# A change to a kernel

A Trainium2 kernel in raw Bass. Each change is traced through the code before it is run; then its result is given, and at the end why.

## The kernel

This version passes the check below. Parts that the changes do not touch are left out, as marked.

~~~python
from contextlib import ExitStack
import numpy as np
import concourse.bass as bass
from concourse import mybir
ALU = mybir.AluOpType
ACT = mybir.ActivationFunctionType
AX = mybir.AxisListType.X
F32 = mybir.dt.float32
BF16 = mybir.dt.bfloat16
U32 = mybir.dt.uint32
I32 = mybir.dt.int32
SEQS, T, D = 16, 512, 128
TAPS = 4
PAD = TAPS - 1
P = 128
NT = T // P
PAIR = (0, 1)
H = 16
DH = D // H
HG = 4
LAT = 32
HD1 = 64
NE1, HID = 32, 64
NE2 = 8
DI, NH3, HP3 = 256, 4, 64
NEG = -1e30
LAYERS = 8
GROUPS, CHOICES = 2, 2
SLOTS_OF_SEQ = CHOICES * NT * GROUPS
BLOCK = 2 * P
BLOCKS = SEQS * T * CHOICES // BLOCK + NE1
REGION = BLOCK + SEQS * T
SPARE = CHOICES * NT * len(PAIR) * P
# ... lines 34 to 40 stand in the diff
        def sb(name, shape, dt=F32):
            return ctx.enter_context(nc.sbuf_tensor(name, shape, dt))
        def pair_sb(name, shape, dt=F32):
            return [sb(f"{name}{q}", shape, dt) for q in PAIR]
        resident = [name for name in dram if name not in SETUP_ONLY + EXPERTS_ONLY]
        W = {name: sb("w_" + name, list(dram[name].shape), dram[name].dtype)[:] for name in resident}
        absorbed_q = sb("absorbed_q", [P, HG, P])
        absorbed_o = sb("absorbed_o", [P, HG, P])
        neg_a = sb("neg_a", [P, NH3])
        one_minus_mu = sb("one_minus_mu", [P, 2])
        minus_half = sb("minus_half", [P, NT])
        taps_in = sb("taps_in", [P, TAPS, 4 * P])
        X = pair_sb("x", [P, NT, D])
        A = pair_sb("a", [P, NT, D])
        B = pair_sb("b", [P, NT, D])
        HR = pair_sb("hres", [P, NT, D])
        F = pair_sb("f", [P, PAD + T])
# ... lines 58 to 60 left out
        SSQ = pair_sb("ssq", [P, NT])
        RS = pair_sb("rs", [P, NT])
        VE = pair_sb("ve", [P, NT])
# ... lines 64 to 67 left out
        back = sb("back", [P, len(PAIR), 2 * SLOTS_OF_SEQ])
# ... lines 69 to 74 left out
        def cut(q, at, *shape):
            n = int(np.prod(shape))
            assert at + n <= 7168
            v = arena[q][:, at:at + n]
            names = " ".join("abc"[:len(shape)])
            kw = {k: s for k, s in zip("abc", shape)}
            return v.rearrange(f"p ({names}) -> p {names}", **kw) if len(shape) > 1 else v
        twin = [ctx.enter_context(nc.psum_tensor(f"twin{i}", [P, 2, 512], F32)) for i in range(4)]
        bank = [twin[i // 2][:, i % 2] for i in range(8)]
        def pb(q, b):
            return bank[4 * q + b]
        def pb3(q, b, n=4):
            return bank[4 * q + b].rearrange("p (t d) -> p t d", t=n)
# ... lines 88 to 198 left out
        mo_fb = [cut(q, 2656, 2, T) for q in PAIR]
# ... lines 200 to 202 left out
        ma_xd = [cut(q, 3584, NT, DI) for q in PAIR]
        ma_z = [cut(q, 4608, NT, DI) for q in PAIR]
# ... lines 205 to 215 stand in the diff
        ex_out = [cut(0, 4096 + T * i, T) for i in range(3)]
        ex_w = [cut(1, 4096 + T * i, 2, 2 * P) for i in range(3)]
# ... lines 218 to 222 left out
        ex_back = flat[:, 1280:1792].rearrange("p (s c) -> p s c", s=SEQS)
# ... lines 224 to 227 left out
        ex_delta = flat[:, 2832:2896].rearrange("p (g e) -> p g e", g=GROUPS)
        ex_found = flat[:, 2896:2912]
# ... lines 230 to 236 stand in the diff
            nc.vector.sem_clear(range(numbers[0], numbers[-1] + 1))
            nc.all_engine_barrier()
# ... lines 239 to 248 left out
        def fetch_rows(pool, sg, numbers):
            for m in numbers:
                q, n = divmod(m, SLOTS_OF_SEQ)
                pool.indirect_dma_start(got[q][:, n], None, sorted_y,
                                        bass.IndirectOffsetOnAxis(ap=back[:, q, n:n + 1].bitcast(U32), axis=0)
                                        ).then_inc(sg["m_got"], 16)
        for first, last in PARTS:
            if first == L1_EXPERTS + 1:
                sg = Signals()
                with nc.Block(no_gpsimd_drain=True) as block:
                    @block.sync
# ... lines 260 to 265 stand in the diff
                        sp.wait_ge(sg["e_starts_out"], 16)
                        sp.dma_start(start_row, starts.rearrange("p v -> (p v)").unsqueeze(0)
                                     ).then_inc(sg["e_start_row"], 16)
                        sp.wait_ge(sg["e_start_row"], 16)
                        sp.wait_ge(sg["m_sent"], 16 * 2 * SLOTS_OF_SEQ)
                        sp.wait_ge(setup["fronts_clear"], 16 * GROUPS)
                        of_block = [sp.alloc_register(f"start_of_block{i}") for i in range(4)]
                        for u in range(UNITS + STORE_LAG):
                            v = u - STORE_LAG
                            if v >= 0:
                                sp.wait_ge(sg["e_y"], v + 1)
# ... lines 277 to 279 left out
                            if u < UNITS:
                                sp.load(of_block, start_row[0:1, 4 * u:4 * (u + 1)])
                                if u >= AHEAD:
                                    sp.wait_ge(sg["e_turn"], u - AHEAD + 1)
# ... lines 284 to 288 left out
                                                 ).then_inc(sg[f"e_in{u % AHEAD}"], 16)
                        for i in range(3):
# ... lines 291 to 299 stand in the diff
                        pool.wait_ge(sg["m_sent"], 16 * 2 * SLOTS_OF_SEQ)
# ... lines 301 to 375 left out
                    def _(dve):
                        chain = [0]
                        def done(ins):
                            chain[0] += 1
                            ins.then_inc(sg["dve_order"], 1)
                            dve.wait_ge(sg["dve_order"], chain[0])
# ... lines 382 to 429 left out
                        for u in range(UNITS + 1):
# ... lines 431 to 437 left out
                            if u >= 1:
# ... lines 439 to 442 left out
                                dve.tensor_copy(ex_out[v % 3].rearrange("p (b c) -> p b c", b=2),
# ... lines 444 to 458 stand in the diff
                                sp.wait_ge(sg["m_x"], q + 1)
                                dst = kept_x[bass.ds(pair, 1), q].rearrange("b (t p) d -> p (b t) d", p=P)
                                sp.dma_start(dst, X[q][:]).then_inc(sg["m_kept"], 16)
                            for q in PAIR:
                                sp.wait_ge(sg["m_routed"], q + 1)
                                dst = routes[bass.ds(pair, 1), q].rearrange("b p c -> p (b c)")
                                sp.dma_start(dst, routed[:, q]).then_inc(sg["m_kept"], 16)
# ... lines 466 to 472 stand in the diff
                            for g in range(HG):
                                for s, rows4 in enumerate((at_k4, at_q4)):
                                    if (q, g, s) == (0, 0, 1):
                                        continue
                                    if g == 0:
                                        sp.wait_ge(sg["l2_roped"], 2 * q + s + 1)
                                    if (q, g, s) == (0, 1, 1):
                                        sp.wait_ge(sg["l2_roped"], 2)
                                    for j in range(HG):
# ... lines 482 to 492 stand in the diff
                        def mask(tag, c, u):
# ... lines 494 to 506 left out
                        def l1_masks():
# ... lines 508 to 510 left out
                            def split(c):
# ... lines 512 to 517 left out
                                pool.tensor_tensor(rest[0], value, parts[:, :, :, 0],
                                                   ALU.subtract).then_inc(sg["l1_part"], 1)
# ... lines 520 to 522 left out
                                pool.tensor_tensor(rest[1], rest[0], parts[:, :, :, 1],
                                                   ALU.subtract).then_inc(sg["l1_part"], 1)
                                pool.wait_ge(sg["l1_part"], 5 * c + 4)
                                pool.tensor_copy(parts[:, :, :, 2], rest[1]).then_inc(sg["l1_part"], 1)
                            for c in range(-2, QUARTETS + 1):
# ... lines 528 to 545 stand in the diff
                                        pool.tensor_scalar(VE[q][:], MV[q][:, :, 1], 1.0, kind[1], ALU.mult,
# ... lines 547 to 551 left out
                                    pool.tensor_tensor(RS[q][:], VE[q][:], minus_half[:],
                                                       ALU.pow).then_inc(sg["rstd_ready"], 1)
# ... lines 554 to 556 left out
                            if layer == L1_ATTENTION:
                                pool.wait_ge(sg["m_sent"], 16 * 2 * SLOTS_OF_SEQ)
# ... lines 559 to 566 stand in the diff
                    @block.vector
                    def _(dve):
# ... lines 569 to 571 left out
                        def done(ins):
                            chain[0] += 1
                            ins.then_inc(sg["dve_order"], 1)
                            dve.wait_ge(sg["dve_order"], chain[0])
                        def rstd():
                            norm[0] += 1
                            dve.wait_ge(sg["rstd_ready"], norm[0])
# ... lines 579 to 594 left out
                        def rms_stats(q, src, sq):
                            done(dve.tensor_tensor(sq, src, src, ALU.mult))
                            dve.tensor_reduce(SSQ[q][:], sq, AX, ALU.add).then_inc(sg["stats_ready"], 1)
                        def rms_apply(q, src, dst, ready):
                            rstd()
                            for t in range(NT):
                                i = dve.tensor_scalar(dst[:, t], src[:, t], RS[q][:, t:t + 1], None, ALU.mult)
                            i.then_inc(sg[ready], 1)
# ... lines 603 to 859 left out
                        def l2_attention():
                            for q in PAIR:
                                add_experts(q)
# ... lines 863 to 868 stand in the diff
                                    dve.scalar_tensor_tensor(at_kq[q][s], pb(q, s), W[bias], W["l2_rope_k"], ALU.add,
# ... lines 870 to 872 left out
                                va = at_va[q][:, :, 0:H * (DH + 1)].rearrange("p t (h c) -> p t h c", h=H)
                                dve.tensor_tensor(va[:, :, :, 0:DH], pb3(q, 2).rearrange("p t (h c) -> p t h c", h=H),
# ... lines 875 to 894 stand in the diff
                                layernorm_apply(q, "n_a")
                            def find(q):
                                lg = mo_lg[q][:, 0:NT, 0:NE2]
# ... lines 898 to 920 left out
                            def experts(q, numbers):
                                for e in numbers:
                                    gated_input(q, e, NE2 * q + e, "n", NE2 * q + e - 1)
# ... lines 924 to 940 left out
                        def l3_mamba():
# ... lines 942 to 1016 left out
                            for q in PAIR:
                                done(dve.tensor_tensor(ma_y[q], ma_y[q], ma_z[q], ALU.mult))
                                done(dve.tensor_tensor(ma_xd[q], ma_y[q], ma_y[q], ALU.mult))
                                dve.tensor_reduce(SSQ[q][:], ma_xd[q], AX, ALU.add).then_inc(sg["stats_ready"], 1)
                                done(dve.tensor_tensor(X[q][:], X[q][:], A[q][:], ALU.add))
                            for q in PAIR:
                                rms_apply(q, ma_y[q], ma_y[q], "l3_y")
                            for q in PAIR:
# ... lines 1025 to 1069 stand in the diff
                                dve.wait_ge(sg["f_gate_mm"], q + 1)
                                done(dve.tensor_tensor(lg, pb(q, 1)[:, 0:NT * NE2].rearrange("p (t e) -> p t e", t=NT),
                                                       W["l3f_bg"].unsqueeze(1).broadcast_to([P, NT, NE2]), ALU.add))
                                done(dve.tensor_reduce(red, lg, AX, ALU.max))
                                dve.tensor_tensor(lg, lg, red.unsqueeze(2).broadcast_to([P, NT, NE2]),
                                                  ALU.subtract).then_inc(sg["f_gate"], 1)
                            def gate_weights(q):
                                lg = mo_lg[q][:, 0:NT, 0:NE2]
                                red = mo_w[q][:, 0, 0:NT]
                                dve.wait_ge(sg["f_gexp"], q + 1)
                                done(dve.tensor_reduce(red, lg, AX, ALU.add))
                                done(dve.reciprocal(red, red))
# ... lines 1082 to 1118 stand in the diff
                        top = [0]
                        def to_f(q, wait, n, ready, scale=1.0, b=0):
                            act.wait_ge(sg[wait], n)
                            act.activation(F[q][:, PAD:], pb(q, b), ACT.Copy, scale=scale).then_inc(sg[ready], 1)
# ... lines 1123 to 1245 left out
                        def l2_attention():
# ... lines 1247 to 1255 left out
                            to_f(1, "l2_turn", 2, "l2_f", b=3)
                            act.wait_ge(sg["l2_roped"], 2)
                            for j in range(HG):
# ... lines 1259 to 1266 stand in the diff
                                           ACT.Copy).then_inc(sg[tag + "_ct"], 1)
                        def l2_moe():
# ... lines 1269 to 1273 left out
                        def l3_mamba():
# ... lines 1275 to 1282 left out
                            for q in PAIR:
# ... lines 1284 to 1295 left out
                                act.activation(sm[:, 9], sm[:, 6], ACT.Exp).then_inc(sg["l3_edec"], 1)
                            n = 0
                            for t in range(NT):
                                for q in PAIR:
# ... lines 1300 to 1302 left out
                                    act.activation(PR[q][:], pb(q, 0), ACT.Exp).then_inc(sg["l3_decay"], 1)
                                    n += 1
                            for q in PAIR:
                                for c in range(2):
# ... lines 1307 to 1331 stand in the diff
                        def turn(q, src, wait, n, ready, b=0):
# ... lines 1333 to 1336 left out
                        def tokens_by(q, b, w, width):
                            for t in range(NT):
                                i = pe.matmul(pb(q, b)[:, t * width:(t + 1) * width],
                                              F[q][:, PAD + t * P:PAD + (t + 1) * P], w, start=True, stop=True)
                            return i
# ... lines 1342 to 1711 left out
                        def l2_attention():
# ... lines 1713 to 1728 left out
                            for q in PAIR:
                                pe.wait_ge(sg["l2_y"], 2 * HG)
                                for t in range(NT):
                                    for j in range(HG):
                                        i = pe.matmul(pb3(q, 1)[:, t], at_y[q][j][:, t * P:(t + 1) * P],
# ... lines 1734 to 1739 stand in the diff
                                    pe.wait_ge(sg[tag + "_fb"], NE2 * q + e - 1)
# ... lines 1741 to 1743 left out
                            if e >= 1:
                                pe.wait_ge(sg[tag + "_fb"], NE2 * q + e)
# ... lines 1746 to 1767 left out
                        def l3_mamba():
# ... lines 1769 to 1852 left out
                            for q in PAIR:
                                pe.wait_ge(sg["l3_yt"], 2 * (q + 1))
                                for t in range(NT):
                                    for c in range(2):
# ... lines 1857 to 1863 stand in the diff
                                pe.wait_ge(sg["f_f"], q + 1)
                                pe.matmul(pb(q, 0)[0:64], W["l3f_wd"], F[q][:, PAD:], start=True,
                                          stop=True).then_inc(sg["f_down_mm"], 1)
                                tokens_by(q, 1, W["l3f_wq"], D).then_inc(sg["f_q_mm"], 1)
                                pe.wait_ge(sg["f_dt"], q + 1)
                                for t in range(NT):
                                    o = pb3(q, 2 + t // 2, 2)[:, t % 2]
                                    pe.matmul(o, ht_dt[q][0:64, t * P:(t + 1) * P], W["l3f_wup"], start=True, stop=False,
# ... lines 1872 to 1905 stand in the diff
TILES_OF = ((3,), (2,), (1, 0))
# ... lines 1907 to 1947 left out
    first = NE1 * REGION + P * (n // GROUPS)[None, :] + i[:, None]
# ... lines 1949 to 1954 left out
def kernel(**inputs):
# ... lines 1956 to 2023 left out
    dram = {k: nc.dram_tensor(k, v.shape, mybir.dt.from_np(v.dtype), kind="ExternalInput").ap() for k, v in a.items()}
    x = np.ascontiguousarray(g["L0_attn_x"]).reshape(SEQS // 2, 2, T, D)
    x_in = nc.dram_tensor("x_in", x.shape, F32, kind="ExternalInput").ap()
# ... lines 2027 to 2035 stand in the diff
    return run(nc, [a], core_ids=[0]).results[0]["x_out"].reshape(SEQS, T, D)
~~~

## The check

Each version is built for the chip and then run in the instruction-level simulator with its race detector on. The run must end, and the outputs must be finite and agree with the reference within bounds. A version can fail by a data race, a semaphore race, a deadlock, NaN or inf, wrong values, a read of memory that it has not written, or a refusal by the build. The simulator fills memory that was never written with NaN and refuses most reads of bytes that still belong to an earlier tile. The race detector takes semaphore waits and drains, with what follows from them, as order. Queue order serves between TensorE's matmuls and transposes, except in the row-tile case below; on another engine it does not order a compute instruction's write after an earlier compute instruction's read, whatever the distance. It also counts as data races, when nothing orders them, two engines on one PSUM bank and 32-partition quadrant, reads included; two matmuls from different row tiles of one tiling mode into one bank and quadrant; and two Pool instructions in which different Q7 cores both read or both write the same 16 partitions, the cores being counted from each operand's start partition. A wait on an engine's compute instruction covers its earlier compute instructions. Most reads of SBUF or PSUM bytes last written under another tensor's name are refused, padding included.

## Change 1, to the kernel above

~~~diff
--- before.py
+++ after.py
@@ -34,7 +34,7 @@
 UNITS = BLOCKS
 AHEAD = 6
 STORE_LAG = 9
-PARTS = ((0, 4), (4, 8))
+PARTS = ((0, 4), (4, 8), (8, 9))
 L1_ATTENTION, L1_EXPERTS, L2_ATTENTION = 2, 3, 4
 def program(nc, dram, x_in, out, sorted_x, sorted_y, kept_x, routes, returns, starts):
     with ExitStack() as ctx:
@@ -205,11 +205,18 @@
         ma_y = [cut(q, 5632, NT, DI) for q in PAIR]
         ma_sm = [cut(q, 6656, 16, 16) for q in PAIR]
         ma_tmp = [cut(q, 6912, DI) for q in PAIR]
-        ht_q = [cut(q, 0, NT, D) for q in PAIR]
-        ht_pr = [cut(q, 512, 2048) for q in PAIR]
-        ht_sc = [cut(q, 2560, NT, H, H) for q in PAIR]
-        ht_o = [cut(q, 3584, NT, D) for q in PAIR]
-        ht_sm = [cut(q, 4096, 2, NT * H) for q in PAIR]
+        spent = W["mo_wgu"]
+        ht_q = [W["l0_wo4"], absorbed_q[:]]
+        ht_o = ht_q
+        ht_kv = [W["l0_cs_feat"].rearrange("p s (u c) -> p (s u) c", u=2),
+                 spent[:, 7168:8192].rearrange("p (t c) -> p t c", t=NT)]
+        ht_sc = [spent[:, 1024 * q:1024 * (q + 1)].rearrange("p (t h g) -> p t h g", t=NT, h=H) for q in PAIR]
+        ht_pr = [spent[:, 2048 * (i + 1):2048 * (i + 2)] for i in range(2)]
+        ht_sm = [spent[:, 6144 + 128 * q:6272 + 128 * q].rearrange("p (s c) -> p s c", s=2) for q in PAIR]
+        ht_norm = [spent[:, 6400 + 12 * q:6412 + 12 * q].rearrange("p (s t) -> p s t", s=3) for q in PAIR]
+        ht_f = [absorbed_o[:].rearrange("p g d -> p (g d)"), spent[:, 6424:6936]]
+        ht_x = [W["l0_w1"].rearrange("p (t d) -> p t d", t=NT), W["l0_w2"]]
+        ht_res = [W["l0_wk4"], W["l0_wq4"]]
         ht_dt = [cut(q, 4224, T) for q in PAIR]
         ex_in = [t[q][:].rearrange("p t d -> p (t d)") for t in (A, B, HR) for q in PAIR]
         ex_wd = [cut(g, 0, NE1 * P) for g in range(GROUPS)]
@@ -230,7 +237,7 @@
         ident, ident_b = W["ident"], W["ident_b"]
         LN = ("ln", 1e-5)
         norms_of_layer = [[LN, ("rms", 1e-6, D), ("rms", 1e-6, D)], [LN], [LN], [LN], [LN], [LN],
-                          [LN, ("rms", 1e-5, D), ("rms", 1e-5, DI)], [LN, ("rms", 1e-6, D), ("rms", 1e-6, D)]]
+                          [LN, ("rms", 1e-5, D), ("rms", 1e-5, DI)], [LN, ("rms", 1e-6, D)]]
         def clear_signals():
             numbers = sorted(s.num for s in pool_of_signals)
             assert numbers == list(range(numbers[0], numbers[-1] + 1)), numbers
@@ -260,6 +267,7 @@
                     def _(sp):
                         for g in range(GROUPS):
                             sp.dma_start(ex_wd[g], dram["mo_wd2"][:, g]).then_inc(sg["e_wd"], 16)
+                        sp.dma_start(kept_x[SEQS // 2], kept_x[0]).then_inc(sg["e_first_x"], 16)
                         sp.dma_start(ex_routes, routes.rearrange("b q p c -> p (b q) c")).then_inc(sg["e_routes"], 16)
                         sp.wait_ge(sg["e_starts"], 1)
                         sp.dma_start(starts, ex_start_i[0:BLOCKS]).then_inc(sg["e_starts_out"], 16)
@@ -291,9 +299,11 @@
                             sp.wait_ge(sg[f"e_stored{i}"], 16 * (UNITS // 3))
                         sp.dma_start(returns[0:SEQS // 2].rearrange("b p c -> p b c"),
                                      ex_back.rearrange("p (b q) c -> p b (q c)", q=2)).then_inc(sg["e_returns"], 16)
-                        sp.dma_start(returns[SEQS // 2], ex_back[:, 0:2].rearrange("p q c -> p (q c)")
-                                     ).then_inc(sg["e_returns"], 16)
-                        sp.wait_ge(sg["e_returns"], 32)
+                        for n in range(2):
+                            sp.dma_start(returns[SEQS // 2 + n], ex_back[:, 2 * n:2 * (n + 1)].rearrange("p q c -> p (q c)")
+                                         ).then_inc(sg["e_returns"], 16)
+                        sp.wait_ge(sg["e_returns"], 48)
+                        sp.wait_ge(sg["e_first_x"], 16)
                     @block.gpsimd
                     def _(pool):
                         send_rows(pool, sg)
@@ -444,15 +454,16 @@
                                                 twin[2 + v % 2][:, :, 0:2 * D]).then_inc(sg["e_y"], 1)
                             if u % 5 == 4 and u // 5 < SEQS:
                                 find_returns(u // 5)
-                        dve.tensor_copy(back[:], ex_back[:, 0:2]).then_inc(sg["e_first_back"], 1)
+                        dve.tensor_copy(back[:], ex_back[:, 2:4]).then_inc(sg["e_first_back"], 1)
                 clear_signals()
-            with nc.Fori(0, SEQS // 2) as pair:
+            with nc.Fori(0, SEQS // 2 if first < LAYERS else 1) as pair:
                 sg = Signals()
                 with nc.Block(no_gpsimd_drain=True) as block:
                     @block.sync
                     def _(sp):
-                        for q in PAIR:
-                            src = (x_in if first == 0 else kept_x)[bass.ds(pair, 1), q].rearrange("b (t p) d -> p (b t) d", p=P)
+                        for q in PAIR if first < LAYERS else ():
+                            src = (x_in[bass.ds(pair, 1), q] if first == 0 else kept_x[bass.ds(pair + 1, 1), q]
+                                   ).rearrange("b (t p) d -> p (b t) d", p=P)
                             sp.dma_start(X[q][:], src).then_inc(sg[f"x_loaded{q}"], 16)
                         if first <= L1_EXPERTS < last:
                             for q in PAIR:
@@ -466,7 +477,7 @@
                             sp.wait_ge(sg["m_kept"], 16 * 2 * len(PAIR))
                         if first == L1_EXPERTS + 1:
                             sp.wait_ge(sg["m_added"], len(PAIR))
-                            sp.dma_start(back[:].rearrange("p q c -> p (q c)"), returns[bass.ds(pair + 1, 1)].rearrange(
+                            sp.dma_start(back[:].rearrange("p q c -> p (q c)"), returns[bass.ds(pair + 2, 1)].rearrange(
                                 "b p c -> p (b c)")).then_inc(sg["m_back"], 16)
                         for q in PAIR if first <= L2_ATTENTION < last else ():
                             sp.wait_ge(sg[f"l2_rows_clear{q}"], 2)
@@ -482,11 +493,11 @@
                                         h = HG * g + j
                                         sp.dma_start(rows4[q][LAT * j:LAT * j + DH, g], at_kq[q][s][DH * h:DH * (h + 1)]
                                                      ).then_inc(sg[f"l2_rows{q}{g}"], 16)
-                        for q in PAIR if last == LAYERS else ():
+                        for q in PAIR if last >= LAYERS else ():
                             dst = out[bass.ds(pair, 1), q].rearrange("b (t p) d -> p (b t) d", p=P)
                             sp.wait_ge(sg["layers_done"], q + 1)
-                            sp.dma_start(dst, X[q][:]).then_inc(sg["x_stored"], 16)
-                        if last == LAYERS:
+                            sp.dma_start(dst, ht_x[q]).then_inc(sg["x_stored"], 16)
+                        if last >= LAYERS:
                             sp.wait_ge(sg["x_stored"], 32)
                     @block.gpsimd
                     def _(pool):
@@ -528,18 +539,57 @@
                                 split(c + 1)
                                 for u in range(STEPS_OF):
                                     mask("l1", c, u)
-                        def l2_masks():
+                        def product(m):
+                            phase, q, t = m // (2 * NT), m // NT % 2, m % NT
+                            if m >= 2:
+                                pool.wait_ge(sg["f_read"], m - 1)
+                            kv = ht_kv[q][:, t]
+                            if phase == 0:
+                                pr = ht_pr[m % 2].rearrange("p (h g d) -> p h g d", h=H, g=H)
+                                left = ht_q[q][:, t].rearrange("p (h d) -> p h d", h=H).unsqueeze(2)
+                                right = kv[:, 0:D].rearrange("p (g d) -> p g d", g=H).unsqueeze(1)
+                                shape = [P, H, H, DH]
+                            else:
+                                pool.wait_ge(sg["f_exp"], q + 1)
+                                pr = ht_pr[m % 2].rearrange("p (h d g) -> p h d g", h=H, d=DH)
+                                left = ht_sc[q][:, t].unsqueeze(2)
+                                right = kv[:, D:2 * D].rearrange("p (g d) -> p d g", g=H).unsqueeze(1)
+                                shape = [P, H, DH, H]
+                            pool.tensor_tensor(pr, left.broadcast_to(shape), right.broadcast_to(shape),
+                                               ALU.mult).then_inc(sg["f_pool"], 1)
+                        def finish_norms():
+                            for q in PAIR:
+                                ssq, ve, rs = (ht_norm[q][:, i] for i in range(3))
+                                pool.wait_ge(sg["f_ssq"], q + 1)
+                                pool.tensor_scalar(ve, ssq, 1.0 / D, 1e-6, ALU.mult, ALU.add).then_inc(sg["f_ve"], 1)
+                                pool.wait_ge(sg["f_ve"], q + 1)
+                                pool.tensor_tensor(rs, ve, minus_half[:], ALU.pow).then_inc(sg["f_rs"], 1)
+                        def l2_clear():
                             for q in PAIR:
                                 pool.memset(at_va[q], 1.0).then_inc(sg["l2_ones"], 1)
                                 pool.memset(at_shift[q], 0.0).then_inc(sg["l2_pads"], 1)
-                            pool.wait_ge(sg["m_back"], 16)
+                        def l2_masks():
                             for c in range(QUARTETS):
                                 for u in range(STEPS_OF):
                                     mask("l2", c, u)
-                                fetch_rows(pool, sg, range(HG * c, HG * (c + 1)))
+                                    if u == 1 and c < HEAD_QUARTETS:
+                                        product(4 + 2 * c)
+                                if c < HEAD_QUARTETS:
+                                    product(5 + 2 * c)
+                        if first == L2_ATTENTION:
+                            l2_clear()
+                            product(0)
+                            product(1)
+                        if first == LAYERS:
+                            for m in range(4 * NT):
+                                product(m)
+                            finish_norms()
                         n = 0
-                        for layer in range(first, last):
+                        for layer in range(first, min(last, LAYERS)):
                             for of_layer, kind in enumerate(norms_of_layer[layer]):
+                                if (layer, of_layer) == (LAYERS - 2, 2):
+                                    pool.wait_ge(sg["m_back"], 16)
+                                    fetch_rows(pool, sg, range(2 * SLOTS_OF_SEQ))
                                 for q in PAIR:
                                     pool.wait_ge(sg["stats_ready"], n + 1)
                                     if kind[0] == "ln":
@@ -559,8 +609,11 @@
                                 forget(pool, sg["m_sent"])
                                 l1_masks()
                             if layer == L2_ATTENTION:
-                                pool.wait_ge(sg["rstd_ready"], n)
+                                product(2)
+                                product(3)
                                 l2_masks()
+                            if layer == L2_ATTENTION + 1:
+                                finish_norms()
                         if first <= L2_ATTENTION < last:
                             pool.wait_ge(sg["m_got"], 16 * 2 * SLOTS_OF_SEQ)
                             forget(pool, sg["m_got"])
@@ -863,6 +916,9 @@
                                 layernorm_stats(q)
                             for q in PAIR:
                                 layernorm_apply(q, "l2_a")
+                            for m in range(2):
+                                take(m, 0)
+                                take(m, 1)
                             for q in PAIR:
                                 for s, bias in enumerate(("l2_bk", "l2_bq")):
                                     dve.wait_ge(sg["l2_qk_mm"], 2 * q + s + 1)
@@ -875,20 +931,37 @@
                                                   W["l2_bv"].rearrange("p (h c) -> p h c", h=H).unsqueeze(1).broadcast_to(
                                                       [P, NT, H, DH]), ALU.add).then_inc(sg["l2_v"], 1)
                             dve.wait_ge(sg["l2_pads"], 2)
+                            take(2, 0)
+                            take(2, 1)
                             def beside(c, u):
-                                pass
+                                if (c, u) in TAKE_STEP:
+                                    take(*TAKE_STEP[c, u])
+                                if (c, u) == (-1, 1):
+                                    head_maxima(0)
+                                if (c, u) == (0, 2):
+                                    head_sums(0)
+                                if (c, u) == (3, 1):
+                                    head_maxima(1)
+                                if (c, u) == (4, 1):
+                                    head_sums(1)
+                                if (c, u) == (5, 1):
+                                    head_outputs(0)
+                                if (c, u) == (7, 1):
+                                    head_outputs(1)
                             twin_attention("l2", beside)
                             for q in PAIR:
                                 done(dve.tensor_tensor(X[q][:], X[q][:],
                                                        W["l2_bo"].unsqueeze(1).broadcast_to([P, NT, D]), ALU.add))
                                 dve.wait_ge(sg["l2_out_mm"], q + 1)
-                                done(dve.tensor_tensor(X[q][:], X[q][:], pb3(q, 1), ALU.add))
+                                dve.tensor_tensor(X[q][:], X[q][:], pb3(q, 1), ALU.add).then_inc(sg["l2_added"], 1)
+                                dve.wait_ge(sg["l2_added"], q + 1)
                                 layernorm_stats(q)
+                            finish()
                         def gated_input(q, e, k, tag, used):
                             dve.wait_ge(sg[tag + "_weights"], k + 1)
                             if e >= 2:
                                 dve.wait_ge(sg[tag + "_up"], used)
-                            dve.tensor_tensor(mo_fb[q][:, e % 2], F[q][:, PAD:], pb(q, 1 + e % 2),
+                            dve.tensor_tensor(mo_fb[q][:, e % 2], ht_f[q] if tag == "f" else F[q][:, PAD:], pb(q, 1 + e % 2),
                                               ALU.mult).then_inc(sg[tag + "_fb"], 1)
                         def l2_moe():
                             for q in PAIR:
@@ -1025,45 +1098,61 @@
                                 dve.wait_ge(sg["l3_out_mm"], q + 1)
                                 done(dve.tensor_tensor(X[q][:], X[q][:], pb3(q, 2), ALU.add))
                                 layernorm_stats(q)
-                        def l3_ffn():
+                        def l3_front():
                             for q in PAIR:
                                 layernorm_apply(q, None)
                                 rms_stats(q, A[q][:], B[q][:])
                             for q in PAIR:
                                 rms_apply(q, A[q], B[q], "f_b")
-                                done(dve.tensor_tensor(HR[q][:], A[q][:],
+                                done(dve.tensor_tensor(ht_res[q], A[q][:],
                                                        W["l3f_bo"].unsqueeze(1).broadcast_to([P, NT, D]), ALU.add))
                             for q in PAIR:
                                 dve.wait_ge(sg["f_q_mm"], q + 1)
-                                done(dve.tensor_tensor(ht_q[q], pb3(q, 1),
-                                                       W["l3f_bq"].unsqueeze(1).broadcast_to([P, NT, D]), ALU.add))
-                                for t in range(NT):
-                                    dve.wait_ge(sg["f_kv_mm"], NT * q + 2 * (t // 2) + 2)
-                                    pr = ht_pr[q].rearrange("p (h g d) -> p h g d", h=H, g=H)
-                                    qb = ht_q[q][:, t].rearrange("p (h d) -> p h d", h=H).unsqueeze(2)
-                                    kb = pb3(q, 2 + t // 2, 2)[:, t % 2, 0:D].rearrange("p (g d) -> p g d", g=H).unsqueeze(1)
-                                    done(dve.tensor_tensor(pr, qb.broadcast_to([P, H, H, DH]), kb.broadcast_to([P, H, H, DH]),
-                                                           ALU.mult))
-                                    done(dve.tensor_reduce(ht_sc[q][:, t], pr, AX, ALU.add))
-                                sc = ht_sc[q].rearrange("p t h g -> p (t h) g")
-                                red = ht_sm[q][:, 0]
-                                done(dve.tensor_reduce(red, sc, AX, ALU.max))
-                                dve.tensor_tensor(sc, sc, red.unsqueeze(2).broadcast_to([P, NT * H, H]),
-                                                  ALU.subtract).then_inc(sg["f_sc"], 1)
-                            def weigh_values(q, t):
-                                pr = ht_pr[q].rearrange("p (h d g) -> p h d g", h=H, d=DH)
-                                ab = ht_sc[q][:, t].unsqueeze(2)
-                                vb = pb3(q, 2 + t // 2, 2)[:, t % 2, D:2 * D].rearrange("p (g d) -> p d g", g=H).unsqueeze(1)
-                                done(dve.tensor_tensor(pr, ab.broadcast_to([P, H, DH, H]), vb.broadcast_to([P, H, DH, H]),
-                                                       ALU.mult))
-                                done(dve.tensor_reduce(ht_o[q][:, t].rearrange("p (h d) -> p h d", h=H), pr, AX, ALU.add))
+                                dve.tensor_tensor(ht_q[q], pb3(q, 1), W["l3f_bq"].unsqueeze(1).broadcast_to([P, NT, D]),
+                                                  ALU.add).then_inc(sg["f_q"], 1)
+                        def take(m, half):
+                            phase, q, t = m // (2 * NT), m // NT % 2, m % NT
+                            dve.wait_ge(sg["f_pool"], m + 1)
+                            heads = slice(H // 2 * half, H // 2 * (half + 1))
+                            if phase == 0:
+                                i = dve.tensor_reduce(ht_sc[q][:, t, heads], ht_pr[m % 2].rearrange(
+                                    "p (h g d) -> p h g d", h=H, g=H)[:, heads], AX, ALU.add)
+                            else:
+                                i = dve.tensor_reduce(ht_o[q][:, t].rearrange("p (h d) -> p h d", h=H)[:, heads],
+                                                      ht_pr[m % 2].rearrange("p (h d g) -> p h d g", h=H, d=DH)[:, heads],
+                                                      AX, ALU.add)
+                            if half == 1:
+                                i.then_inc(sg["f_read"], 1)
+                        def head_maxima(q):
+                            sc = ht_sc[q].rearrange("p t h g -> p (t h) g")
+                            red = ht_sm[q][:, 0]
+                            dve.wait_ge(sg["f_read"], NT * (q + 1))
+                            done(dve.tensor_reduce(red, sc, AX, ALU.max))
+                            dve.tensor_tensor(sc, sc, red.unsqueeze(2).broadcast_to([P, NT * H, H]),
+                                              ALU.subtract).then_inc(sg["f_sc"], 1)
+                        def head_sums(q):
+                            red = ht_sm[q][:, 1]
+                            dve.wait_ge(sg["f_exp"], q + 1)
+                            done(dve.tensor_reduce(red, ht_sc[q].rearrange("p t h g -> p (t h) g"), AX, ALU.add))
+                            done(dve.reciprocal(red, red))
+                        def head_outputs(q):
+                            o = ht_o[q].rearrange("p t (h d) -> p (t h) d", h=H)
+                            dve.wait_ge(sg["f_read"], 2 * NT + NT * (q + 1))
+                            dve.tensor_tensor(o, o, ht_sm[q][:, 1].unsqueeze(2).broadcast_to([P, NT * H, DH]),
+                                              ALU.mult).then_inc(sg["f_o"], 1)
+                        def finish():
                             def residual(q):
                                 dve.wait_ge(sg["f_out_mm"], q + 1)
-                                done(dve.tensor_tensor(HR[q][:], HR[q][:], pb3(q, 1), ALU.add))
-                                rms_stats(q, HR[q][:], B[q][:])
-                                done(dve.tensor_tensor(X[q][:], X[q][:], HR[q][:], ALU.add))
+                                done(dve.tensor_tensor(ht_res[q], ht_res[q], pb3(q, 1), ALU.add))
+                                done(dve.tensor_tensor(B[q][:], ht_res[q], ht_res[q], ALU.mult))
+                                dve.tensor_reduce(ht_norm[q][:, 0], B[q][:], AX, ALU.add).then_inc(sg["f_ssq"], 1)
+                                done(dve.tensor_tensor(ht_x[q], ht_x[q], ht_res[q], ALU.add))
                             def second_norm(q):
-                                rms_apply(q, HR[q], B[q], "f_b2")
+                                dve.wait_ge(sg["f_rs"], q + 1)
+                                for t in range(NT):
+                                    i = dve.tensor_scalar(B[q][:, t], ht_res[q][:, t], ht_norm[q][:, 2, t:t + 1], None,
+                                                          ALU.mult)
+                                i.then_inc(sg["f_b2"], 1)
                             def gate(q):
                                 lg = mo_lg[q][:, 0:NT, 0:NE2]
                                 red = mo_w[q][:, 0, 0:NT]
@@ -1082,37 +1171,39 @@
                                 done(dve.tensor_tensor(lg, lg, red.unsqueeze(2).broadcast_to([P, NT, NE2]), ALU.mult))
                                 thirds(lg, mo_c3[q][:, 0:NT * 12].bitcast(BF16).rearrange("p (g s e) -> p g s e", s=3, e=NE2),
                                        "f_c3")
-                            for q in PAIR:
-                                sc = ht_sc[q].rearrange("p t h g -> p (t h) g")
-                                red = ht_sm[q][:, 1]
-                                dve.wait_ge(sg["f_exp"], q + 1)
-                                done(dve.tensor_reduce(red, sc, AX, ALU.add))
-                                done(dve.reciprocal(red, red))
-                                for t in range(NT):
-                                    weigh_values(q, t)
-                                    if q == 1:
-                                        (residual, second_norm, gate, gate_weights)[t](0)
-                                o = ht_o[q].rearrange("p t (h d) -> p (t h) d", h=H)
-                                dve.tensor_tensor(o, o, red.unsqueeze(2).broadcast_to([P, NT * H, DH]),
-                                                  ALU.mult).then_inc(sg["f_o"], 1)
                             def experts(q, numbers):
                                 for e in numbers:
                                     gated_input(q, e, NE2 * q + e, "f", NE2 * q + e - 1)
+                            residual(0)
                             residual(1)
+                            second_norm(0)
+                            second_norm(1)
+                            gate(0)
+                            gate(1)
+                            gate_weights(0)
                             experts(0, (0, 1))
-                            second_norm(1)
-                            experts(0, (2,))
-                            gate(1)
-                            experts(0, (3, 4))
                             gate_weights(1)
-                            experts(0, (5, 6, 7))
+                            experts(0, range(2, NE2))
                             for q in PAIR:
                                 if q == 1:
                                     experts(1, range(NE2))
                                 dve.wait_ge(sg["f_up"], NE2 * (q + 1))
-                                dve.tensor_tensor(X[q][:], X[q][:], pb3(q, 3), ALU.add).then_inc(sg["layers_done"], 1)
+                                dve.tensor_tensor(ht_x[q], ht_x[q], pb3(q, 3), ALU.add).then_inc(sg["layers_done"], 1)
+                        def finish_alone():
+                            for m in range(2 * NT):
+                                take(m, 0)
+                                take(m, 1)
+                            for q in PAIR:
+                                head_maxima(q)
+                            for q in PAIR:
+                                head_sums(q)
+                                for m in range(2 * NT + NT * q, 3 * NT + NT * q):
+                                    take(m, 0)
+                                    take(m, 1)
+                                head_outputs(q)
+                            finish()
                         for layer in (l0_attention, l0_channel_mix, l1_attention, l1_route, l2_attention, l2_moe,
-                                      l3_mamba, l3_ffn)[first:last]:
+                                      l3_mamba, l3_front, finish_alone)[first:last]:
                             layer()
                     @block.scalar
                     def _(act):
@@ -1259,8 +1350,12 @@
                                 act.dma_start(at_q4[0][LAT * j:LAT * j + DH, 0], at_kq[0][1][DH * j:DH * (j + 1)]
                                               ).then_inc(sg["l2_rows00"], 16)
                             def beside(c, u):
-                                pass
+                                if (c, u) == (0, 0):
+                                    head_exponents(0)
+                                if (c, u) == (4, 0):
+                                    head_exponents(1)
                             twin_attention("l2", beside)
+                            finish()
                         def small_ct(q, tag):
                             act.wait_ge(sg[tag + "_ct_mm"], q + 1)
                             act.activation(mo_ct[q].bitcast(BF16)[0:24, 0:T], pb(q, 2).bitcast(BF16)[0:24, 0:T],
@@ -1307,25 +1402,42 @@
                                     act.wait_ge(sg["l3_yt_mm"], 2 * q + c + 1)
                                     act.activation(ma_xc[q][:, c], pb(q, c), ACT.Copy,
                                                    scale=W["l3_gw"][:, c:c + 1]).then_inc(sg["l3_yt"], 1)
-                        def l3_ffn():
+                        def l3_front():
                             for q in PAIR:
                                 to_f(q, "f_turn", q + 1, "f_f", W["l3f_g1"][:, 0:1])
+                            for q in PAIR:
+                                act.activation(ht_x[q], X[q][:], ACT.Copy).then_inc(sg["f_x"], 1)
                             for q in PAIR:
                                 act.wait_ge(sg["f_down_mm"], q + 1)
                                 act.activation(ht_dt[q][0:64], pb(q, 0)[0:64], ACT.Identity,
                                                bias=W["l3f_bd"][0:64, 0:1]).then_inc(sg["f_dt"], 1)
                             for q in PAIR:
-                                act.wait_ge(sg["f_sc"], q + 1)
-                                act.activation(ht_sc[q], ht_sc[q], ACT.Exp, scale=DH ** -0.5).then_inc(sg["f_exp"], 1)
-                            for q in PAIR:
-                                to_f(q, "f_turn2", q + 1, "f_f2")
-                                to_f(q, "f_turn3", q + 1, "f_f3", W["l3f_g2"][:, 0:1])
+                                for half in range(2):
+                                    act.wait_ge(sg["f_kv_mm"], NT * q + 2 * (half + 1))
+                                    act.activation(ht_kv[q][:, 2 * half:2 * (half + 1)], pb3(q, 2 + half, 2),
+                                                   ACT.Copy).then_inc(sg["f_kv"], 1)
+                        def head_exponents(q):
+                            act.wait_ge(sg["f_sc"], q + 1)
+                            act.activation(ht_sc[q], ht_sc[q], ACT.Exp, scale=DH ** -0.5).then_inc(sg["f_exp"], 1)
+                        def finish():
+                            for q in PAIR:
+                                act.wait_ge(sg["f_turn2"], q + 1)
+                                act.activation(ht_f[q], pb(q, 0), ACT.Copy).then_inc(sg["f_f2"], 1)
+                            for q in PAIR:
+                                act.wait_ge(sg["f_turn3"], q + 1)
+                                act.activation(ht_f[q], pb(q, 0), ACT.Copy, scale=W["l3f_g2"][:, 0:1]).then_inc(sg["f_f3"], 1)
+                            for q in PAIR:
                                 act.wait_ge(sg["f_gate"], q + 1)
                                 act.activation(mo_lg[q][:, 0:NT, 0:NE2], mo_lg[q][:, 0:NT, 0:NE2],
                                                ACT.Exp).then_inc(sg["f_gexp"], 1)
+                            for q in PAIR:
                                 small_ct(q, "f")
+                        def finish_alone():
+                            for q in PAIR:
+                                head_exponents(q)
+                            finish()
                         for layer in (l0_attention, l0_channel_mix, l1_attention, l1_route, l2_attention, l2_moe,
-                                      l3_mamba, l3_ffn)[first:last]:
+                                      l3_mamba, l3_front, finish_alone)[first:last]:
                             layer()
                     @block.tensor
                     def _(pe):
@@ -1734,6 +1846,7 @@
                                                       W["l2_wo4"][:, j], start=(j == 0), stop=(j == HG - 1),
                                                       skip_group_check=True)
                                 i.then_inc(sg["l2_out_mm"], 1)
+                            finish(True)
                         def expert_step(q, e, tag, weights):
                             if e < NE2:
                                 if e >= 2:
@@ -1857,7 +1970,7 @@
                                         i = pe.matmul(pb3(q, 2)[:, t], ma_xc[q][:, c, t * P:(t + 1) * P], W["l3_wout"][:, c],
                                                       start=(c == 0), stop=(c == 1), skip_group_check=True)
                                 i.then_inc(sg["l3_out_mm"], 1)
-                        def l3_ffn():
+                        def l3_front():
                             for q in PAIR:
                                 turn(q, B[q], "f_b", q + 1, "f_turn")
                             for q in PAIR:
@@ -1872,34 +1985,46 @@
                                               skip_group_check=True)
                                     pe.matmul(o, W["ones"][0:1, :], W["l3f_bup"], start=False, stop=True,
                                               skip_group_check=True).then_inc(sg["f_kv_mm"], 1)
-                            def output(q):
+                        def finish(behind_attention=False):
+                            def by_f(q, b, w, width):
+                                for t in range(NT):
+                                    i = pe.matmul(pb(q, b)[:, t * width:(t + 1) * width], ht_f[q][:, t * P:(t + 1) * P], w,
+                                                  start=True, stop=True)
+                                return i
+                            for q in PAIR:
                                 turn(q, ht_o[q], "f_o", q + 1, "f_turn2")
+                            for q in PAIR:
                                 pe.wait_ge(sg["f_f2"], q + 1)
-                                tokens_by(q, 1, W["l3f_wo"], D).then_inc(sg["f_out_mm"], 1)
-                            def gate(q):
+                                if behind_attention:
+                                    pe.wait_ge(sg["l2_added"], q + 1)
+                                by_f(q, 1, W["l3f_wo"], D).then_inc(sg["f_out_mm"], 1)
+                            for q in PAIR:
                                 turn(q, B[q], "f_b2", q + 1, "f_turn3")
+                            for q in PAIR:
                                 pe.wait_ge(sg["f_f3"], q + 1)
-                                tokens_by(q, 1, W["l3f_wg"], NE2).then_inc(sg["f_gate_mm"], 1)
+                                by_f(q, 1, W["l3f_wg"], NE2).then_inc(sg["f_gate_mm"], 1)
                             def experts(q, steps):
                                 for e in steps:
                                     expert_step(q, e, "f", W["l3f_we"])
-                            output(0)
-                            gate(0)
                             small_turn(0, "f")
-                            output(1)
                             pe.wait_ge(sg["f_ct"], 1)
-                            experts(0, (0, 1, 2))
-                            gate(1)
-                            experts(0, (3, 4, 5))
+                            experts(0, (0, 1))
                             small_turn(1, "f")
-                            experts(0, (6, 7, 8))
+                            experts(0, range(2, NE2 + 1))
                             pe.wait_ge(sg["f_ct"], 2)
                             experts(1, range(NE2 + 1))
+                        def finish_alone():
+                            finish()
                         for layer in (l0_attention, l0_channel_mix, l1_attention, l1_route, l2_attention, l2_moe,
-                                      l3_mamba, l3_ffn)[first:last]:
+                                      l3_mamba, l3_front, finish_alone)[first:last]:
                             layer()
                 clear_signals()
 QUARTETS = len(PAIR) * HG
+HEAD_QUARTETS = 6
+TAKE_STEP = {(-2, 1): (3, 0), (-2, 3): (3, 1)}
+for c_ in range(HEAD_QUARTETS):
+    TAKE_STEP[c_ + 1, 0], TAKE_STEP[c_ + 1, 2] = (4 + 2 * c_, 0), (4 + 2 * c_, 1)
+    TAKE_STEP[c_ + 1, 4], TAKE_STEP[c_ + 1, 5] = (5 + 2 * c_, 0), (5 + 2 * c_, 1)
 STATE_BANK = ((4, 5, 4), (6, 7, 5))
 ROWS_BANK = ((1, 5), (6, 7))
 STEPS_OF = 6
@@ -2027,9 +2152,9 @@
     out = nc.dram_tensor("x_out", x.shape, F32, kind="ExternalOutput").ap()
     sorted_x = [nc.dram_tensor(f"sorted_x{i}", (NE1 * REGION + SPARE, D), F32).ap() for i in range(GROUPS)]
     sorted_y = nc.dram_tensor("sorted_y", (GROUPS * BLOCKS * BLOCK, D), F32).ap()
-    kept_x = nc.dram_tensor("kept_x", x.shape, F32).ap()
+    kept_x = nc.dram_tensor("kept_x", (SEQS // 2 + 1, len(PAIR), T, D), F32).ap()
     routes = nc.dram_tensor("routes", (SEQS // 2, len(PAIR), P, 3 * SLOTS_OF_SEQ), F32).ap()
-    returns = nc.dram_tensor("returns", (SEQS // 2 + 1, P, len(PAIR) * 2 * SLOTS_OF_SEQ), F32).ap()
+    returns = nc.dram_tensor("returns", (SEQS // 2 + 2, P, len(PAIR) * 2 * SLOTS_OF_SEQ), F32).ap()
     starts = nc.dram_tensor("starts", (BLOCKS, 2 * GROUPS), I32).ap()
     program(nc, dram, x_in, out, sorted_x, sorted_y, kept_x, routes, returns, starts)
     a["x_in"] = x
~~~

### Trace

1. Hunks in diff order.
- PARTS gains (8, 9).
- The ht_* buffers move from the arena into l0 weights, absorbed_q, absorbed_o and slices of W["mo_wgu"].
- norms_of_layer[7] loses its second rms entry.
- The expert block copies kept_x[0] to kept_x[8], stores returns[8] and returns[9], and seeds back from ex_back[:, 2:4].
- The pair loop runs once for part three. X comes from kept_x[pair+1], back from returns[pair+2].
- The output store reads ht_x instead of X.
- Pool gains product, finish_norms and l2_clear, and fetch_rows moves into layer 6.
- DVE, ACT and PE split l3_ffn into l3_front and finish, with head work inside twin_attention.
- TAKE_STEP and HEAD_QUARTETS are added, and the DRAM tensors grow.

2. Which pair lands where? Iteration p of part (4, 8) loads kept_x[p+1], and its finish works on what the previous iteration's l3_front left. Iteration 0 loads pair 1 and stores weight garbage to out[0]. Iteration 1 stores pair 1 to out[1]. Iteration 7 loads kept_x[8], a copy of pair 0, and stores pair 7 to out[7]. Part (8, 9) then runs finish_alone and stores pair 0 to out[0]. The indexing is right.

3. Do the expert outputs match? Before the loop back holds ex_back[:, 2:4], pair 1. Iteration 0 loads returns[2] for iteration 1. Iteration 6 loads returns[8], pair 0, for iteration 7. Iteration 7 loads returns[9], which exists because the tensor has SEQS//2+2 = 10 entries. The three returns DMAs meet `sp.wait_ge(sg["e_returns"], 48)`, and the kept_x copy meets e_first_x at 16.

4. Do the mo_wgu slices overlap? ht_sc is 0-2048, ht_pr 2048-6144, ht_sm 6144-6400, ht_norm 6400-6424, ht_f[1] 6424-6936, ht_kv[1] 7168-8192. They are disjoint. The shape and dtype of mo_wgu and the l0 weights, and how fully absorbed_q is written, are on lines left out. In iteration 0 the reads of ht_q, ht_kv, ht_res and ht_x fall on weight bytes under the same tensor names; ht_sc, ht_pr, ht_sm and ht_norm are written before use.

5. Does the product/take handshake stall? `pool.wait_ge(sg["f_read"], m - 1)` gates two ht_pr slots.
- First trips: products 0 and 1 go freely, product(2) needs f_read 1 and product(3) needs 2. DVE takes 0, 1 and 2 before twin_attention, and 3 at (-2,1) and (-2,3).
- Middle: product(8) is at c=2, u=1 and needs f_exp 1. ACT gives it at (0,0), after DVE's head_maxima(0) at (-1,1), which needs f_read 4. product(12) at c=4 needs f_exp 2. That comes from ACT at (4,0) after head_maxima(1) at (3,1), which needs f_read 8; take 7 completes at (2,5).
- Last: head_outputs(0) at (5,1) needs f_read 12, and take 11 completes at (4,5). head_outputs(1) at (7,1) needs 16, and take 15 completes at (6,5).

No cycle shows.

6. Does ht_o = ht_q clobber live data? Phase-1 takes write ht_o[q] after f_pool of m ≥ 8, a Pool instruction later than all phase-0 reads of ht_q, and a wait on an engine's compute instruction covers its earlier compute instructions. Closed.

7. Do Pool's norm counts match? Layer 5's LN waits stats from the layernorm_stats calls ahead of `finish()` on DVE. finish_norms follows that and waits f_ssq. DVE residual increments f_ssq, then second_norm waits f_rs. Layer 7 now produces LN and one rms, as l3_front consumes. The order is sound.

8. PSUM in finish behind attention: PE writes pb(q,1) in by_f, while DVE still adds pb3(q,1) into X. `pe.wait_ge(sg["l2_added"], q + 1)` is behind that read. pb(q,0) is rewritten by turn3 after f_b2, itself after f_out_mm, itself after f_f2, the ACT read. Gate results in pb(q,1) are read before f_c3, and the experts wait f_ct after it. The mo_fb buffers pass to l2_moe only after DVE waits f_up up to 16. These hold on the printed lines.

9. Does the output store, whose source changed, hold its source still? In iteration p the store is
`sp.wait_ge(sg["layers_done"], q + 1)` then `sp.dma_start(dst, ht_x[q]).then_inc(sg["x_stored"], 16)`.
layers_done now comes from the end of finish(), which DVE runs inside l2_attention, layer 4. Layers 5, 6 and 7 still follow in the same iteration. Before the change layers_done was the last thing of the iteration, so only the sp wait at the end was needed.

Layer 7's l3_front on ACT holds
`act.activation(ht_x[q], X[q][:], ACT.Copy).then_inc(sg["f_x"], 1)`,
which overwrites the same bytes: W["l0_w1"] for q=0, W["l0_w2"] for q=1.

10. What orders that write after the DMA's read? ACT's preceding waits in l3_front are two f_turn waits through to_f. f_turn comes from PE after f_b from DVE, and DVE is past its own `tensor_tensor(ht_x[q], ht_x[q], pb3(q, 3), ...)`. So DVE's access is ordered before the copy, but the DMA's is not. The only printed wait on x_stored is `sp.wait_ge(sg["x_stored"], 32)`, the last act of the sync stream.

Could another semaphore carry it? After the stores sp does nothing else in the iteration except that wait. The m_back load and l2_rows DMAs are issued before the stores, so their completion says nothing of the stores. Could unprinted unchanged lines of layers 5 or 6 wait x_stored? In the preceding code the store waited for layers_done from layer 7, so a wait in an earlier layer would have hung; there is none. l3_front's ACT body is printed whole.

With p = 0: layers_done reaches 1, sp issues the store of ht_x[0], and ACT later writes ht_x[0] with x_stored anywhere from 0 to 32. The Trainium skill states in its DMA page that the ordering a kernel author has is the completion semaphore, with the full increment. Time distance through l2_moe and l3_mamba is not order.

11. Remaining places. f_x, f_kv and f_q have no waiter; their consumers sit in the next iteration, past the block end and clear_signals, and only Pool is exempt from the block's drain. Pool's last increments, f_rs and f_pool, are awaited by DVE. fetch_rows in layer 6 waits m_back, which follows m_added, so got is no longer being read. l2_clear now runs at the block's start; which arena bytes at_va shares is on lines left out.

12. Weighing: the DMA read of ht_x against ACT's copy into ht_x is unordered on every schedule, in each iteration of part (4, 8), starting with the first. The unseen shapes and written extents of the borrowed weights are only possible faults. The forecast is a data race on the output staging buffer, found in the first iteration of the second part; the values themselves would likely come out right.

Verdict before the run: it fails with a data race (chance of passing: 7 in 100).

### Result

The version failed with a data race.

~~~text
RaceCondition: Single-core race (core 0)
WRITE(w_l0_w1) without proper synchronization with prior op READ(w_l0_w1) that updates signal16 to 16, but this WRITE only waited on signal16 >= 0 since its last clear or decrement (544 increments before that are not counted). The prior op is SDMA packets on HWDGE queue of SP (qSPDynamicHW) engines 0,1,2,3,4,5,6,7,8,9,10,11,12,13,14,15 (#486 on engine 0).
Prior Instruction I-11221 :  SP DMACopy out=[dt.float32@x_out_set:R[SP_tmp_11219][[128, 128], [16384, 4], [1, 128]], R64[SP_bcreg1_lo:SP_bcreg1_hi]] in=[dt.float32@w_l0_w1_set:[[512, 128], [128, 4], [1, 128]], R64[SP_bcreg1_lo:SP_bcreg1_hi]] queue=qSPDynamicHW mode=Copy oob_is_err=True cce_op=AluOpType.bypass single_packet=False ant_dge_precooked=True  update:S[signal16]+=16
Current Instruction I-12859 : ACT Activation out=[dt.float32@w_l0_w1_set:[[512, 128], [1, 512]]] in=[dt.float32@x0_set:[[512, 128], [1, 512]], 0, 1, 0] func=ActivationFunctionType.Copy  update:S[signal117]++1
~~~

## Trying a fix

Steps 9 and 10 found this fault. I-11221 is SP's store of `ht_x[0]`, w_l0_w1, raising signal16 to 16, thus `x_stored`; I-12859 is ACT's copy over it, which waited only for 0. ACT needs the full 32, because both stores share that semaphore.

~~~diff
--- before.py
+++ after.py
@@ -1406,4 +1406,5 @@
                             for q in PAIR:
                                 to_f(q, "f_turn", q + 1, "f_f", W["l3f_g1"][:, 0:1])
+                            act.wait_ge(sg["x_stored"], 32)
                             for q in PAIR:
                                 act.activation(ht_x[q], X[q][:], ACT.Copy).then_inc(sg["f_x"], 1)
~~~

At 32 both stores have finished reading, so neither copy can meet one. The wait adds no cycle: SP needs only `layers_done`, which DVE raises in `finish()` during layer 4, before ACT's layer 7, and `l3_front` runs only in the part that issues these stores each iteration. The count starts afresh through `clear_signals()`. The remaining risk is a second fault, likely in the borrowed weights or the arena bytes whose lines are left out. Chance of passing: 80 in 100.

The patched version passed the check.

The patched version passed, which confirms the cure under this check; it was not run on a chip. One wait orders both copies behind both stores; no part of the change is given up, only the freedom of ACT's copies, and of the ACT work queued behind them, to run before the stores end. "SP needs only `layers_done`" is false: SP also waits for `m_added`, `l2_rows_clear` and `l2_roped`. The lines that raise these are left out, so that the wait adds no cycle is borne out by the pass and not by the printed code alone.

## Why change 1 failed

A DMA's read of its source is known to be over once its full completion count has arrived, and here nothing else ordered ACT's write behind that read. The rule shows in the message and stands in the Trainium skill's DMA page: the completion semaphore is the ordering an author has. Before the change the store read X after the last layer, and SP's closing wait held the block open. A chip lacks the order too, so x_out could receive the next pair's values; not run.

The trace in hindsight. The trace's verdict was right, and steps 9 and 10 decided it. Step 11 is false in "Pool's last increments, f_rs and f_pool". In part (4, 8) `finish_norms()` runs at layer 5, and the loop goes on through layers 6 and 7, so `rstd_ready` comes last; f_rs is last only in part (8, 9). Step 5's f_read counts recount correctly (4, 8, 12, 16), but "No cycle shows" rested on `twin_attention`, which is left out. Step 8's "These hold on the printed lines" is too strong, because the order runs through `turn` and `small_turn`, whose bodies are left out. Step 1 is false for `ht_dt`, which stays in the arena, and for `ht_kv`, `ht_norm`, `ht_f`, `ht_x` and `ht_res`, which are new and did not come from it. The patched version's pass, with one wait added, settles the doubts on borrowed weights and on at_va's bytes as far as this check goes. That the failing version's values "would likely come out right" was not shown.

To carry over. When a store moves to the middle of an iteration and its source becomes a buffer that a compute engine refills later in that iteration, check that the refilling engine waits, directly or through another engine, for the store's full completion count or for something else that is ordered after the store's read.
